# A change to a kernel

A Trainium2 kernel in Tile for eight cores. Each change is traced through the code before it is run; then its result is given, and at the end why.

## The inputs

From the reference program:

~~~python
kernel_name = 'mk_adaln_d1_jaxref_r4_3e8f2e'
~~~

The reference program's inputs, by name, type and shape, before any split over the cores:

~~~text
L0_attn_x: bfloat16 [4, 512, 512]
L0_attn_Wxproj: bfloat16 [257, 512]
L0_attn_Winproj: bfloat16 [128, 512]
L0_attn_Woutproj: bfloat16 [512, 128]
L0_attn_conv_w: bfloat16 [512, 1, 4]
L0_attn_conv_b: bfloat16 [512]
L0_attn_A_log: bfloat16 [128]
L0_attn_D: bfloat16 [512]
L0_ffn_w_router: bfloat16 [2, 512]
L0_ffn_w_fc: bfloat16 [2, 2048, 512]
L0_ffn_w_proj: bfloat16 [2, 512, 2048]
L0_c: bfloat16 [4, 512]
L0_wmod: bfloat16 [512, 3072]
~~~

## The kernel

This version passes the check below.

~~~python
import numpy as np
import concourse.bass as bass
import concourse.tile as tile
from concourse import mybir
from concourse.kernels.custom_comms.mesh import tile_mesh_alltoall_device
from concourse.libnrt import PhysicalAddress, get_dma_mask_from_physical
F32 = mybir.dt.float32
BF16 = mybir.dt.bfloat16
F16 = mybir.dt.float16
I32 = mybir.dt.int32
AF = mybir.ActivationFunctionType
ALU = mybir.AluOpType
ET = mybir.EngineType
L, D, S, H = 512, 512, 128, 2048
T = 256
DT = D // 128
HT = H // 128
NS = 384
EPS = 1e-5
HM_SCALE = 1.0 / 64
PIECES = ((0, 2, 0, 256), (0, 1, 256, 512), (1, 2, 256, 512))
def input_shard_spec():
    b = ("core_a", "core_b")
    return {"L0_attn_x": (b, None, None), "L0_wmod": (None, b + ("hbm",))}
def kernel(tc, ins, outs):
    nc = tc.nc
    out = outs[0]
    g = lambda n: ins["L0_" + n]
    x, cvec, wmod = g("attn_x"), g("c"), g("wmod")
    Wx, Win, Wout = g("attn_Wxproj"), g("attn_Winproj"), g("attn_Woutproj")
    conv_w, conv_b, A_log, Dv = g("attn_conv_w"), g("attn_conv_b"), g("attn_A_log"), g("attn_D")
    w_r, w_fc, w_pj = g("ffn_w_router"), g("ffn_w_fc"), g("ffn_w_proj")
    V, A, G, P, SP = nc.vector, nc.scalar, nc.gpsimd, nc.tensor, nc.sync
    with (
        tc.sbuf_pool(name="sb", bufs=1) as sb,
        tc.sbuf_pool(name="wk", bufs=3) as wk,
        tc.psum_pool(name="ps", bufs=8) as ps,
    ):
        def psum(shape, dt=F32, name="ps"):
            return ps.tile(shape, dt, tag="bank", name=name)
        def st(shape, dt, name):
            return sb.tile(shape, dt, name=name)
        res = [st([128, j1 - j0, hi - lo], BF16, f"res{i}") for i, (j0, j1, lo, hi) in enumerate(PIECES)]
        every = [st([128, 8, j1 - j0, hi - lo], BF16, f"every{i}") for i, (j0, j1, lo, hi) in enumerate(PIECES)]
        with tc.manual_schedule(), nc.allow_non_contiguous_dma(reason="tiny vectors"):
            xh = st([128, 2, D], BF16, "xh")
            xo = st([128, 2, D], BF16, "xo")
            xb = x[0].rearrange("(n p) d -> p n d", p=128)
            SP.dma_start(out=xh[:], in_=xb[:, 0:2, :])
            wsh = st([128, DT, 384], BF16, "wsh")
            SP.dma_start(out=wsh[:], in_=wmod.rearrange("(k p) n -> p k n", p=128))
            half = SP.partition_id() % 2
            SP.dma_start(out=xo[:], in_=xb[:, bass.ds(half * 2, 2), :])
            cw = st([128, DT, 4], BF16, "cw")
            SP.dma_start(out=cw[:], in_=conv_w[:, 0, :].rearrange("(k p) t -> p k t", p=128))
            wd = st([128, DT], BF16, "wd")
            SP.dma_start(out=wd[:], in_=Wx[2 * S].rearrange("(k p) -> p k", p=128))
            tbl = nc.inline_tensor(np.stack([np.zeros((128, 1)), np.ones((128, 1))]).astype(np.float32))
            flag = st([128, 1, 1], F32, "flag")
            SP.dma_start(out=flag[:], in_=tbl[bass.ds(half, 1), :, :].rearrange("a p o -> p a o"))
            cbv = st([128, DT], BF16, "cbv")
            SP.dma_start(out=cbv[:], in_=conv_b.rearrange("(k p) -> p k", p=128))
            wo = st([128, DT, S], BF16, "wo")
            SP.dma_start(out=wo[:], in_=Wout.rearrange("(k p) s -> p k s", p=128))
            dv = st([128, DT], BF16, "dv")
            SP.dma_start(out=dv[:], in_=Dv.rearrange("(k p) -> p k", p=128))
            wrc = st([128, 2, DT], BF16, "wrc")
            SP.dma_start(out=wrc[:], in_=w_r.rearrange("e (k p) -> p e k", p=128))
            al = st([128, 1], BF16, "al")
            SP.dma_start(out=al[:], in_=A_log.rearrange("(p o) -> p o", o=1))
            wfT = st([128, 2, DT, H], BF16, "wfT")
            wpT = st([128, 2, HT, D], BF16, "wpT")
            wxT = st([128, DT, 2 * S], BF16, "wxT")
            winT = st([128, DT, S], BF16, "winT")
            def weight_loads():
                SP.dma_start_transpose(out=wxT[:], in_=Wx[0:2 * S, :])
                SP.dma_start_transpose(out=winT[:], in_=Win[:, :])
                for e in range(2):
                    for c in range(2):
                        SP.dma_start_transpose(out=wfT[:, e, :, c * 1024:(c + 1) * 1024],
                                               in_=w_fc[e, c * 1024:(c + 1) * 1024, :])
                for c in range(2):
                    for e in range(2):
                        SP.dma_start_transpose(out=wpT[:, e, :, c * 256:(c + 1) * 256],
                                               in_=w_pj[e, c * 256:(c + 1) * 256, :])
            ct = st([16, 128], BF16, "ct")
            A.dma_start(out=ct[:], in_=cvec.rearrange("b (k p) -> (b k) p", p=128))
            A.preload_act_table_set("natural_log_exp_and_others")
            silu_e = st([16, 128], F32, "silu_e")
            A.activation(silu_e[:], ct[:], AF.Exp, scale=-1.0)
            A.activation(silu_e[:], silu_e[:], AF.Ln, bias=1.0)
            A.activation(silu_e[:], silu_e[:], AF.Exp, scale=-1.0)
            warm = st([128, 512], BF16, "warm")
            V.memset(warm[:], 0.25)
            iota = st([128, 2, NS], F16, "iota")
            for j in range(2):
                G.iota(iota[:, j, :], pattern=[[1, NS]], base=-128 * j, channel_multiplier=-1,
                       allow_small_or_imprecise_dtypes=True)
            nst = st([128, 2], F32, "nst")
            G.iota(nst[:], pattern=[[-128, 2]], base=NS, channel_multiplier=-1, allow_small_or_imprecise_dtypes=True)
            ones_h = st([128, 128], F16, "ones_h")
            G.memset(ones_h[:], 1.0)
            eps_t = st([128, 1], F32, "eps_t")
            G.memset(eps_t[:], EPS)
            hT = [st([128, L + 3], F16, f"hT{d}") for d in range(DT)]
            for d in range(DT):
                G.memset(hT[d][:, 0:3], 0.0)
            id16 = st([128, 128], F16, "id16")
            V.tensor_scalar(id16[:], iota[:, 0, 0:128], 0.0, None, ALU.is_equal)
            idb = st([128, 128], BF16, "idb")
            V.tensor_copy(idb[:], id16[:])
            po = [psum([128, D], F32, f"po{j}") for j in range(2)]
            def warmup(n, pt=po[1]):
                for i in range(n):
                    P.matmul(pt[:], warm[:, 0:128], warm[:], start=True, stop=True, skip_group_check=True)
            warmup(8)
            sc = st([128, 4, DT], F16, "sc")
            scr = st([16, 128], F16, "scr")
            msend = st([128, 8, 3], F32, "msend")
            mod = st([128, 8, 3], F32, "mod")
            pm = psum([128, 3, 4], F32, "pm")
            def mod_share():
                for m in range(3):
                    for k in range(DT):
                        P.matmul(pm[:, m, :], wsh[:, k, m * 128:(m + 1) * 128], sc[:, :, k], start=k == 0, stop=k == DT - 1)
                for h in range(2):
                    V.tensor_copy(msend[:, h::2, :], pm[:].rearrange("p m b -> p b m"))
                tile_mesh_alltoall_device(tc, mod[:], msend[:], replica_groups=[list(range(8))])
                weight_loads()
            modc = mod[:].rearrange("p r m -> p (r m)")
            sa_, ca_, ga_, sb_, cb_, gb_ = [modc[:, 4 * i:4 * i + 4] for i in range(6)]
            n16 = st([128, 4, D], F16, "n16")
            st6 = st([128, 4, 6], F32, "st6")
            mv1 = [st([128, 2, 2], F32, f"mv1_{i}") for i in range(2)]
            rs1 = [st([128, 2], F32, f"rs1_{i}") for i in range(2)]
            nm1 = [st([128, 1], F32, "nm1")]
            xsrc = lambda j: (xh if j < 2 else xo)[:, j % 2, :]
            def rstd(i):
                A.activation(rs1[i][:], mv1[i][:, :, 1], AF.Ln, bias=eps_t[:])
                A.activation(rs1[i][:], rs1[i][:], AF.Exp, scale=-0.5)
            dk = [st([128, 4, 128], F16, f"dk{d}") for d in range(DT)]
            def taps(eng, d, ks):
                for k in ks:
                    if eng is A:
                        A.activation(dk[d][:, k, :], id16[:], AF.Copy, scale=cwf[:, d, k:k + 1])
                    else:
                        eng.tensor_scalar(dk[d][:, k, :], id16[:], cwf[:, d, k:k + 1], None, ALU.mult)
            def bn(j):
                V.bn_stats(st6[:, j, :], xsrc(j))
            def ag(j):
                V.bn_aggr(mv1[j // 2][:, j % 2, :], st6[:, j, :])
            def norm(j):
                m, r = mv1[j // 2][:, j % 2, 0:1], rs1[j // 2][:, j % 2:j % 2 + 1]
                if j != 1:
                    V.tensor_scalar(n16[:, j, :], xsrc(j), m, r, ALU.subtract, ALU.mult)
                else:
                    A.activation(n16[:, j, :], xsrc(j), AF.Identity, scale=r, bias=nm1[j // 2][:])
            def negmean(i):
                V.scalar_tensor_tensor(nm1[i][:], mv1[i][:, 1, 0:1], -1.0, rs1[i][:, 1:2], ALU.mult, ALU.mult)
            bn(0)
            V.tensor_mul(scr[:], silu_e[:], ct[:])
            pt16 = psum([128, 16], F16, "tpc")
            P.transpose(pt16[:], scr[:], id16[0:16, 0:16])
            bn(1)
            V.tensor_copy(sc[:].rearrange("p b k -> p (b k)"), pt16[:])
            ag(0)
            ag(1)
            rstd(0)
            cwf = st([128, DT, 4], F32, "cwf")
            A.copy(cwf[:], cw[:])
            bn(2)
            mod_share()
            bn(3)
            negmean(0)
            norm(1)
            ag(2)
            ag(3)
            rstd(1)
            norm(0)
            taps(A, 0, (0, 1))
            taps(G, 1, (0, 1, 2, 3))
            wdr = st([128, DT, 128], BF16, "wdr")
            G.tensor_copy(wdr[:], wd[:].unsqueeze(2).to_broadcast([128, DT, 128]))
            cbf = st([128, DT], F32, "cbf")
            G.tensor_copy(cbf[:], cbv[:])
            norm(2)
            norm(3)
            taps(A, 0, (2, 3))
            taps(G, 2, (0, 1, 2, 3))
            xT = st([128, DT, T], BF16, "xT")
            ptx = psum([128, DT, T], BF16, "ptx")
            for d in range(DT):
                for j in range(2):
                    P.transpose(ptx[:, d, j * 128:(j + 1) * 128], xo[:, j, d * 128:(d + 1) * 128], idb[:])
            warmup(6)
            ptt = [psum([128, L], F16, f"tp{d}") for d in range(DT)]
            def tp(j):
                for d in range(DT):
                    P.transpose(ptt[d][:, j * 128:(j + 1) * 128], n16[:, j, d * 128:(d + 1) * 128], id16[:])
            tp(0)
            tp(1)
            warmup(2)
            tp(2)
            tp(3)
            warmup(2)
            for j in range(2):
                P.matmul(po[j][:], idb[:], xo[:, j, :], start=True, stop=False, skip_group_check=True)
            ca1f = st([128, 4], F32, "ca1f")
            V.tensor_scalar(ca1f[:], ca_, 1.0, flag[:, 0, :], ALU.add, ALU.mult)
            sa1f = st([128, 4], F32, "sa1f")
            V.tensor_scalar(sa1f[:], sa_, flag[:, 0, :], None, ALU.mult)
            ca1 = st([128, 4], F32, "ca1")
            V.tensor_scalar(ca1[:], ca_, 1.0, None, ALU.add)
            for d in range(DT):
                for hf in range(2):
                    c_, a_ = (ca1f[:], sa1f[:]) if hf == 0 else (ca1[:], sa_)
                    o = hT[d][:, 3 + hf * T:3 + hf * T + T]
                    i = ptt[d][:, hf * T:(hf + 1) * T]
                    if d % 2 == 0:
                        V.tensor_scalar(o, i, c_[:, d:d + 1], a_[:, d:d + 1], ALU.mult, ALU.add)
                    else:
                        A.activation(o, i, AF.Identity, scale=c_[:, d:d + 1], bias=a_[:, d:d + 1])
            taps(V, 3, (0, 1, 2, 3))
            gsrc = modc.rearrange("p (x y) -> p x y", y=12)[:, :, 8:12]
            g2 = st([128, 2, 4], F32, "g2")
            gab = st([128, 2, 4], F32, "gab")
            gtmp = st([128, 2, 4], F32, "gtmp")
            V.tensor_scalar(g2[:], gsrc, 2.0, None, ALU.mult)
            V.tensor_scalar(gab[:], gsrc, 0.0, 0.5, ALU.is_ge, ALU.subtract)
            V.scalar_tensor_tensor(gtmp[:], g2[:], -1.0, g2[:], ALU.mult, ALU.max)
            V.scalar_tensor_tensor(gab[:], gtmp[:], 0.5, gab[:], ALU.max, ALU.mult)
            ga, gcl = gab[:, 0, :], gab[:, 1, :]
            a_neg = st([128, 1], F32, "a_neg")
            A.activation(a_neg[:], al[:], AF.Exp)
            G.tensor_scalar(a_neg[:], a_neg[:], -1.0, None, ALU.mult)
            gas = st([128, DT], F32, "gas")
            G.tensor_scalar(gas[:], ga, 1.0 / HM_SCALE, None, ALU.mult)
            dg = st([128, DT], F32, "dg")
            G.tensor_mul(dg[:], ga, dv[:])
            wdc = st([128, DT], F32, "wdc")
            G.tensor_sub(wdc[:], wrc[:, 1, :], wrc[:, 0, :])
            R = st([128, DT, 4], F16, "R")
            G.memset(R[:, :, 2], 1.0)
            G.memset(R[:, :, 3], 0.0)
            sb1 = st([128, 8], F32, "sb1")
            G.tensor_copy(sb1[:, 0:4], sb_)
            G.tensor_scalar(sb1[:, 4:8], cb_, 1.0, None, ALU.add)
            wrp = st([128, DT], F32, "wrp")
            G.tensor_mul(wrp[:], sb1[:, 4:8], wdc[:])
            G.tensor_copy(R[:, :, 0], wrp[:])
            G.tensor_sub(R[:, :, 1], wrp[:], R[:, :, 0])
            junk4 = st([128, DT], F32, "junk4")
            G.tensor_mul(junk4[:], sb1[:, 0:4], wdc[:])
            ones_f = st([128, 128], F32, "ones_f")
            G.memset(ones_f[:], 1.0)
            mones = st([128, 128], F16, "mones")
            G.memset(mones[:], -1.0)
            dD = st([128, DT, 128], F16, "dD")
            for d in range(DT):
                G.tensor_scalar(dD[:, d, :], id16[:], dg[:, d:d + 1], None, ALU.mult)
            RD32 = st([128, DT, 2], F32, "RD32")
            RD = st([128, DT, 4], F16, "RD")
            G.tensor_mul(RD32[:, :, 0], wrp[:], dg[:])
            G.tensor_copy(RD32[:, :, 1], dg[:])
            G.tensor_copy(RD[:, :, 0::2], RD32[:])
            G.tensor_sub(RD[:, :, 1::2], RD32[:], RD[:, :, 0::2])
            tri = st([128, 2, 128], F16, "tri")
            trc = st([128, 128], F16, "trc")
            G.tensor_scalar(trc[:], iota[:, 0, 0:128], 0.0, -1.0, ALU.is_ge, ALU.mult)
            for j in range(2):
                G.tensor_scalar(tri[:, j, :], id16[:], nst[:, j:j + 1], None, ALU.mult)
                G.tensor_add(tri[:, j, :], tri[:, j, :], trc[:])
            xc = [[st([128, T], F16, f"xc{d}{i}") for i in range(2)] for d in range(DT)]
            def conv(d, i):
                pt = psum([128, T], F32, "conv")
                for k in range(4):
                    P.matmul(pt[:], dk[d][:, k, :], hT[d][:, i * T + k:i * T + k + T], start=k == 0, stop=k == 3)
                if d % 2 == 0:
                    A.activation(xc[d][i][:], pt[:], AF.Identity, bias=cbf[:, d:d + 1])
                else:
                    V.tensor_scalar(xc[d][i][:], pt[:], cbf[:, d:d + 1], None, ALU.add)
            pB, px = [], []
            bup = [st([128, T], F32, f"bup{i}") for i in range(2)]
            bu = [st([128, T], F32, f"bu{i}") for i in range(2)]
            hs = [st([128, T], F32, f"hs{i}") for i in range(2)]
            wog = st([128, DT, S], F16, "wog")
            def fold_out(ds):
                for d in ds:
                    V.tensor_scalar(wog[:, d, :], wo[:, d, :], gas[:, d:d + 1], None, ALU.mult)
            def projB(i):
                pB.append(psum([128, T], F32, f"pB{i}"))
                for d in range(DT):
                    P.matmul(pB[i][:], wxT[:, d, 0:S], hT[d][:, 3 + i * T:3 + i * T + T], start=d == 0, stop=d == DT - 1)
            def projx(i):
                px.append(psum([128, T], F32, f"px{i}"))
                for d in range(DT):
                    P.matmul(px[i][:], winT[:, d, :], xc[d][i][:], start=d == 0, stop=d == DT - 1)
            conv(0, 0)
            pd = psum([128, L], F32, "pd")
            for d in range(DT):
                P.matmul(pd[:], wdr[:, d, :], hT[d][:, 3:L + 3], start=d == 0, stop=d == DT - 1)
            u = st([128, L], F32, "u")
            conv(1, 0)
            A.activation(u[:], pd[:], AF.Abs)
            A.activation(u[:], u[:], AF.Exp, scale=-1.0)
            A.activation(u[:], u[:], AF.Ln, bias=1.0)
            conv(2, 0)
            conv(3, 0)
            delta = st([128, L], F32, "delta")
            V.scalar_tensor_tensor(delta[:], pd[:], 0.0, u[:], ALU.max, ALU.add)
            dA = st([128, L], F32, "dA")
            A.activation(dA[:], delta[:], AF.Exp, scale=a_neg[:])
            A.copy(xT[:], ptx[:])
            projB(0)
            V.tensor_mul(bup[0][:], delta[:, 0:T], pB[0][:])
            conv(0, 1)
            conv(1, 1)
            projx(0)
            conv(2, 1)
            conv(3, 1)
            V.tensor_mul(bu[0][:], px[0][:], bup[0][:])
            V.tensor_tensor_scan(hs[0][:], dA[:, 0:T], bu[0][:], 0.0, ALU.mult, ALU.add)
            fold_out((0, 1, 2, 3))
            projB(1)
            V.tensor_mul(bup[1][:], delta[:, T:L], pB[1][:])
            projx(1)
            pw = psum([128, D], F16, "tpw")
            for d in range(DT):
                P.transpose(pw[:, d * 128:(d + 1) * 128], wog[:, d, :], id16[:])
            woT = st([128, D], F16, "woT")
            A.copy(woT[:], pw[:])
            V.tensor_mul(bu[1][:], px[1][:], bup[1][:])
            V.tensor_tensor_scan(hs[1][:], dA[:, T:L], bu[1][:], hs[0][:, T - 1:T], ALU.mult, ALU.add)
            pC = psum([128, T], F32, "pC")
            for d in range(DT):
                P.matmul(pC[:], wxT[:, d, S:2 * S], hT[d][:, 3 + T:3 + L], start=d == 0, stop=d == DT - 1)
            hm = st([128, T], F16, "hm")
            V.scalar_tensor_tensor(hm[:], pC[:], HM_SCALE, hs[1][:], ALU.mult, ALU.mult)
            pv = psum([128, 4], F32, "pv")
            for d in range(DT):
                P.matmul(pv[:], wog[:, d, :], R[:, d, :], start=d == 0, stop=d == DT - 1)
            v0 = st([128, 4], F32, "v0")
            A.copy(v0[:], pv[:])
            v32 = st([128, 2], F32, "v32")
            G.tensor_add(v32[:], v0[:, 0::2], v0[:, 1::2])
            vv = st([128, 4], F16, "vv")
            G.tensor_copy(vv[:, 0::2], v32[:])
            G.tensor_sub(vv[:, 1::2], v32[:], vv[:, 0::2])
            sp_ = st([128, 2], F32, "sp_")
            junk5 = st([128, DT], F32, "junk5")
            A.activation(junk5[:], wrp[:], AF.Copy, accum_out=sp_[:, 0:1])
            A.activation(junk5[:], junk4[:], AF.Copy, accum_out=sp_[:, 1:2])
            for j in range(2):
                for d in range(DT):
                    P.matmul(po[j][:, d * 128:(d + 1) * 128], xc[d][1][:, j * 128:(j + 1) * 128], dD[:, d, :],
                             start=False, stop=False, skip_group_check=True)
            qm = psum([128, 2, 4], F32, "qm")
            for j in range(2):
                for d in range(DT):
                    P.matmul(qm[:, j, :], xT[:, d, j * 128:(j + 1) * 128], R[:, d, :], start=d + j == 0, stop=False,
                             skip_group_check=True)
                for d in range(DT):
                    P.matmul(qm[:, j, :], xc[d][1][:, j * 128:(j + 1) * 128], RD[:, d, :], start=False, stop=False,
                             skip_group_check=True)
            pS = psum([128, 2], F32, "pS")
            P.matmul(pS[:], ones_f[:], sp_[:], start=True, stop=True)
            S01 = st([128, 2], F32, "S01")
            A.copy(S01[:], pS[:])
            S0n = st([128, 1], F32, "S0n")
            A.activation(S0n[:], S01[:, 1:2], AF.Copy, scale=-1.0)
            for j in range(2):
                hj = hm[:, j * 128:(j + 1) * 128]
                P.matmul(qm[:, j, :], hj, vv[:], start=False, stop=True, skip_group_check=True)
            for j in range(2):
                P.matmul(po[j][:], hm[:, j * 128:(j + 1) * 128], woT[:], start=False, stop=True, skip_group_check=True)
            wbank = psum([128, 512], F32, "warm2")
            warmup(8, wbank)
            junk = st([128, D], F32, "junk")
            ssq = st([128, 1], F32, "ssq")
            vr = st([128, 3], F32, "vr")
            st2 = st([128, 6], F32, "st2")
            qc = st([128, 2, 4], F32, "qc")
            qs = st([128, 2, 2], F32, "qs")
            sm = st([128, 2], F32, "sm")
            mm = st([128, 1], F32, "mm")
            zc = st([128, 2], F32, "zc")
            V.tensor_copy(qc[:], qm[:])
            V.tensor_add(qs[:], qc[:, :, 0::2], qc[:, :, 1::2])
            V.tensor_scalar(sm[:], qs[:, :, 1], -1.0 / D, None, ALU.mult)
            A.activation(junk[:], po[1][:], AF.Square, accum_out=ssq[:])
            V.bn_stats(st2[:], po[0][:])
            V.tensor_mul(mm[:], sm[:, 1:2], sm[:, 1:2])
            V.bn_aggr(vr[:, 0:2], st2[:])
            V.scalar_tensor_tensor(vr[:, 2:3], ssq[:], 1.0 / D, mm[:], ALU.mult, ALU.subtract)
            V.scalar_tensor_tensor(zc[:], sm[:], S01[:, 0:1], qs[:, :, 0], ALU.mult, ALU.add)
            rs2 = st([128, 2], F32, "rs2")
            A.activation(rs2[:], vr[:, 1:3], AF.Ln, bias=eps_t[:])
            A.activation(rs2[:], rs2[:], AF.Exp, scale=-0.5)
            nm2 = st([128, 2], F32, "nm2")
            z = st([128, 2], F32, "z")
            e1 = st([128, 2], F16, "e1")
            V.tensor_mul(z[:], zc[:], rs2[:])
            V.tensor_mul(nm2[:], sm[:], rs2[:])
            V.tensor_scalar(e1[:], z[:], S0n[:], None, ALU.is_gt)
            n2 = st([128, 2, D], BF16, "n2")
            A.activation(n2[:, 0, :], po[0][:], AF.Identity, scale=rs2[:, 0:1], bias=nm2[:, 0:1])
            pr = psum([128, 3], F32, "rank")
            P.matmul(pr[:, 0:1], tri[:, 0, :], e1[:, 0:1], start=True, stop=True, skip_group_check=True)
            P.matmul(pr[:, 1:2], mones[:], e1[:, 0:1], start=True, stop=False, skip_group_check=True)
            P.matmul(pr[:, 1:2], tri[:, 1, :], e1[:, 1:2], start=False, stop=True, skip_group_check=True)
            P.matmul(pr[:, 2:3], ones_h[:], e1[:, 0:1], start=True, stop=False, skip_group_check=True)
            P.matmul(pr[:, 2:3], ones_h[:], e1[:, 1:2], start=False, stop=True, skip_group_check=True)
            warmup(4, wbank)
            A.activation(n2[:, 1, :], po[1][:], AF.Identity, scale=rs2[:, 1:2], bias=nm2[:, 1:2])
            pos = pr
            perm = st([128, 2, NS], BF16, "perm")
            for j in range(2):
                V.tensor_scalar(perm[:, j, :], iota[:, j, :], pos[:, j:j + 1], None, ALU.is_equal)
            eo_i = st([128, 1], I32, "eo_i")
            h2T = st([128, DT, NS], BF16, "h2T")
            ptg = [psum([128, NS], F32, "gat") for d in range(DT)]
            for j in range(2):
                for d in range(DT):
                    P.matmul(ptg[d][:], n2[:, j, d * 128:(d + 1) * 128], perm[:, j, :], start=j == 0, stop=j == 1)
            for lo, hi in ((0, 128), (128, NS)):
                for d in range(DT):
                    o, i = h2T[:, d, lo:hi], ptg[d][:, lo:hi]
                    if d % 2:
                        V.tensor_scalar(o, i, sb1[:, 4 + d:5 + d], sb1[:, d:d + 1], ALU.mult, ALU.add)
                    else:
                        A.activation(o, i, AF.Identity, scale=sb1[:, 4 + d:5 + d], bias=sb1[:, d:d + 1])
            V.tensor_scalar(eo_i[:], pos[:, 2:3], 128.5, None, ALU.is_gt)
            x1 = st([128, 2, D], F32, "x1")
            A.copy(x1[:, 0, :], po[0][:])
            V.tensor_copy(x1[:, 1, :], po[1][:])
            pw_ = st([128, 2], F32, "pw_")
            A.activation(pw_[:], z[:], AF.Abs, bias=S01[:, 1:2])
            A.activation(pw_[:], pw_[:], AF.Exp, scale=-1.0)
            V.tensor_scalar_add(pw_[:], pw_[:], 1.0)
            V.reciprocal(pw_[:], pw_[:])
            aT = [st([128, HT, 128], BF16, f"aT{b}") for b in range(3)]
            permT = st([128, 3, T], BF16, "permT")
            gb_rep = st([128, DT, 128], F16, "gb_rep")
            G.tensor_copy(gb_rep[:], gcl.unsqueeze(2).to_broadcast([128, DT, 128]))
            gbr = st([128, D], F32, "gbr")
            def fc(pt, e, blk, hts):
                for i, ht in enumerate(hts):
                    for d in range(DT):
                        P.matmul(pt[:, i, :], wfT[:, e, d, ht * 128:(ht + 1) * 128], h2T[:, d, blk * 128:(blk + 1) * 128],
                                 start=d == 0, stop=d == DT - 1)
            pend = []
            def act_end():
                if pend:
                    V.tensor_mul(*pend.pop())
            def act(pt, blk, h4):
                hb = wk.tile([128, 4, 128], BF16, name="hb")
                mx = wk.tile([128, 4, 128], BF16, name="mx")
                A.copy(hb[:], pt[:])
                V.tensor_scalar(mx[:], hb[:], 0.25, None, ALU.mult)
                act_end()
                V.tensor_max(mx[:], mx[:], hb[:])
                pend.append((aT[blk][:, h4 * 4:(h4 + 1) * 4, :], mx[:], hb[:]))
            def proj(pt, e, blk, lo, hi):
                for ht in range(HT):
                    P.matmul(pt[:], aT[blk][:, ht, :], wpT[:, e, ht, lo:hi], start=ht == 0, stop=ht == HT - 1)
            def chosen(fn):
                with tc.If(eo > 0) as cmp:
                    fn(1)
                with cmp.Else():
                    fn(0)
            for e in range(2):
                for h4 in range(HT // 4):
                    pt = psum([128, 4, 128], F32, "fc")
                    fc(pt, e, 2 * e, range(h4 * 4, h4 * 4 + 4))
                    act(pt, 2 * e, h4)
                if e == 0:
                    for b in range(3):
                        pt = psum([128, T], BF16, "tpp")
                        for j in range(2):
                            P.transpose(pt[:, j * 128:(j + 1) * 128], perm[:, j, b * 128:(b + 1) * 128], idb[:])
                        A.copy(permT[:, b, :], pt[:])
            eo = P.value_load(eo_i[0:1, 0:1], min_val=0, max_val=1)
            pts = [psum([128, 4, 128], F32, "fc") for _ in range(4)]
            chosen(lambda e: [fc(pts[h4], e, 1, range(h4 * 4, h4 * 4 + 4)) for h4 in range(4)])
            for h4 in range(4):
                act(pts[h4], 1, h4)
            act_end()
            prow = psum([128, 512], F32, "row_gb")
            for d in range(DT):
                P.matmul(prow[:, d * 128:(d + 1) * 128], gb_rep[:, d, :], id16[:], start=True, stop=True, skip_group_check=True)
            A.copy(gbr[:], prow[:])
            ys = [[st([128, 256], BF16, f"ys{c}{e}") for e in range(2)] for c in range(2)]
            yo = st([128, D], BF16, "yo")
            CS = ((0, 256), (256, 512))
            hts = tuple(range(HT))
            def part(pt, c, e, h):
                lo, hi = CS[c]
                for ht in h:
                    P.matmul(pt[:], aT[2 * e][:, ht, :], wpT[:, e, ht, lo:hi], start=ht == 0, stop=ht == HT - 1)
            def out_e(pt, c, e):
                lo, hi = CS[c]
                V.tensor_mul(ys[c][e][:], pt[:], gbr[:, lo:hi])
            def fin(pts, c, blk):
                lo, hi = CS[c]
                y = yo[:, lo:hi] if blk == 1 else ys[c][blk // 2][:]
                n = (0, 1, 2).index(blk)
                for j in range(2):
                    P.matmul(pts[j][:], permT[:, blk, j * 128:(j + 1) * 128], y, start=n == 0, stop=n == 2)
            def fin_out(pts, c):
                lo, hi = CS[c]
                for j in range(2):
                    r = res[0][:, j, :] if c == 0 else res[1 + j][:, 0, :]
                    V.scalar_tensor_tensor(r, pts[j][:], pw_[:, j:j + 1], x1[:, j, lo:hi], ALU.mult, ALU.add)
            pj = [[psum([128, 256], F32, "pj") for e in range(2)]]
            part(pj[0][0], 0, 0, hts)
            part(pj[0][1], 0, 1, hts)
            out_e(pj[0][0], 0, 0)
            out_e(pj[0][1], 0, 1)
            pto = psum([128, 512], F32, "pj")
            chosen(lambda e: proj(pto, e, 1, 0, 512))
            V.tensor_mul(yo[:], pto[:], gbr[:])
            pj.append([psum([128, 256], F32, "pj") for e in range(2)])
            part(pj[1][0], 1, 0, hts[:8])
            f0 = [psum([128, 256], F32, "fin") for j in range(2)]
            for blk in (0, 1, 2):
                fin(f0, 0, blk)
            fin_out(f0, 0)
            part(pj[1][0], 1, 0, hts[8:])
            out_e(pj[1][0], 1, 0)
            part(pj[1][1], 1, 1, hts[:8])
            f1 = [psum([128, 256], F32, "fin") for j in range(2)]
            fin(f1, 1, 0)
            fin(f1, 1, 1)
            part(pj[1][1], 1, 1, hts[8:])
            out_e(pj[1][1], 1, 1)
            fin(f1, 1, 2)
            fin_out(f1, 1)
        outv = out.rearrange("b (h j p) d -> p (b h) j d", h=2, j=2)
        with tc.collective(replica_groups=[list(range(8))], shared_outs=[e[:] for e in every], sems=len(PIECES)) as cc:
            recv = list(cc.sems)
            for arm in tc.SwitchCoreId([ET.Pool, ET.SP], n=128):
                rank = arm.logical % 8
                if rank == 0:
                    tot = 0
                    for r in range(1, 8):
                        tot += bin(_mask(arm, r, 0)).count("1")
                    cc.wait_entry_barrier(synchronizes=[e[:] for e in every])
                    for i, (j0, j1, lo, hi) in enumerate(PIECES):
                        nc.gpsimd.dma_start(out=outv[:, 0, j0:j1, lo:hi], in_=res[i][:])
                        cc.wait_inc(recv[i], tot, acquire=[every[i][:]])
                        nc.sync.dma_start(out=outv[:, 1:8, j0:j1, lo:hi], in_=every[i][:, 1:8])
                else:
                    pa = _core(arm, 0)
                    for i in range(len(PIECES)):
                        cc.remote_dma(every[i][:, rank], res[i][:], remote_sem=recv[i], pid=pa.pnc, routing_id=pa.rid,
                                      dma_engine_mask=_mask(arm, rank, 0))
def _core(arm, r):
    from concourse.libnrt import logical_to_physical_core_id
    lg = arm.logical - arm.logical % 8 + r
    return PhysicalAddress.from_phys(logical_to_physical_core_id(lg), node_id=arm.pa.node_id)
def _mask(arm, src, dst):
    return get_dma_mask_from_physical(_core(arm, src).phys, _core(arm, dst).phys)
~~~

## The check

Each version is built for the chip and then run in the instruction-level simulator with its race detector on. The run must end, and the outputs must be finite and agree with the reference within bounds. A version can fail by a data race, a semaphore race, a deadlock, NaN or inf, wrong values, a read of memory that it has not written, or a refusal by the build. The simulator fills memory that was never written with NaN and refuses most reads of bytes that still belong to an earlier tile. Tile gives a tile its slot at its first write; tiles of one tag take their slots in the order in which the code first writes them, while other ready work may be reordered; a deadlock over slots is found when the kernel is built.

## Change 1, to the kernel above

~~~diff
--- before.py
+++ after.py
@@ -15,7 +15,9 @@
 T = 256
 DT = D // 128
 HT = H // 128
-NS = 384
+NS = 320
+NC = 384
+BLK = 64
 EPS = 1e-5
 HM_SCALE = 1.0 / 64
 PIECES = ((0, 2, 0, 256), (0, 1, 256, 512), (1, 2, 256, 512))
@@ -92,10 +94,13 @@
             A.activation(silu_e[:], silu_e[:], AF.Exp, scale=-1.0)
             warm = st([128, 512], BF16, "warm")
             V.memset(warm[:], 0.25)
-            iota = st([128, 2, NS], F16, "iota")
-            for j in range(2):
-                G.iota(iota[:, j, :], pattern=[[1, NS]], base=-128 * j, channel_multiplier=-1,
-                       allow_small_or_imprecise_dtypes=True)
+            iota = st([128, 2, NC], F16, "iota")
+            for j in range(2):
+                for c0, c1, s0 in ((0, 128, 0), (128, 256, 192), (256, 320, 128), (320, 384, 128)):
+                    G.iota(iota[:, j, c0:c1], pattern=[[1, c1 - c0]], base=s0 - 128 * j, channel_multiplier=-1,
+                           allow_small_or_imprecise_dtypes=True)
+            tok = st([128, 2], F32, "tok")
+            G.iota(tok[:], pattern=[[128, 2]], base=0, channel_multiplier=1, allow_small_or_imprecise_dtypes=True)
             nst = st([128, 2], F32, "nst")
             G.iota(nst[:], pattern=[[-128, 2]], base=NS, channel_multiplier=-1, allow_small_or_imprecise_dtypes=True)
             ones_h = st([128, 128], F16, "ones_h")
@@ -133,7 +138,6 @@
             st6 = st([128, 4, 6], F32, "st6")
             mv1 = [st([128, 2, 2], F32, f"mv1_{i}") for i in range(2)]
             rs1 = [st([128, 2], F32, f"rs1_{i}") for i in range(2)]
-            nm1 = [st([128, 1], F32, "nm1")]
             xsrc = lambda j: (xh if j < 2 else xo)[:, j % 2, :]
             def rstd(i):
                 A.activation(rs1[i][:], mv1[i][:, :, 1], AF.Ln, bias=eps_t[:])
@@ -151,12 +155,7 @@
                 V.bn_aggr(mv1[j // 2][:, j % 2, :], st6[:, j, :])
             def norm(j):
                 m, r = mv1[j // 2][:, j % 2, 0:1], rs1[j // 2][:, j % 2:j % 2 + 1]
-                if j != 1:
-                    V.tensor_scalar(n16[:, j, :], xsrc(j), m, r, ALU.subtract, ALU.mult)
-                else:
-                    A.activation(n16[:, j, :], xsrc(j), AF.Identity, scale=r, bias=nm1[j // 2][:])
-            def negmean(i):
-                V.scalar_tensor_tensor(nm1[i][:], mv1[i][:, 1, 0:1], -1.0, rs1[i][:, 1:2], ALU.mult, ALU.mult)
+                V.tensor_scalar(n16[:, j, :], xsrc(j), m, r, ALU.subtract, ALU.mult)
             bn(0)
             V.tensor_mul(scr[:], silu_e[:], ct[:])
             pt16 = psum([128, 16], F16, "tpc")
@@ -171,12 +170,11 @@
             bn(2)
             mod_share()
             bn(3)
-            negmean(0)
-            norm(1)
             ag(2)
             ag(3)
             rstd(1)
             norm(0)
+            norm(1)
             taps(A, 0, (0, 1))
             taps(G, 1, (0, 1, 2, 3))
             wdr = st([128, DT, 128], BF16, "wdr")
@@ -216,7 +214,7 @@
                     c_, a_ = (ca1f[:], sa1f[:]) if hf == 0 else (ca1[:], sa_)
                     o = hT[d][:, 3 + hf * T:3 + hf * T + T]
                     i = ptt[d][:, hf * T:(hf + 1) * T]
-                    if d % 2 == 0:
+                    if d % 2 == 0 or (d == 3 and hf == 1):
                         V.tensor_scalar(o, i, c_[:, d:d + 1], a_[:, d:d + 1], ALU.mult, ALU.add)
                     else:
                         A.activation(o, i, AF.Identity, scale=c_[:, d:d + 1], bias=a_[:, d:d + 1])
@@ -264,18 +262,12 @@
             G.tensor_copy(RD32[:, :, 1], dg[:])
             G.tensor_copy(RD[:, :, 0::2], RD32[:])
             G.tensor_sub(RD[:, :, 1::2], RD32[:], RD[:, :, 0::2])
-            tri = st([128, 2, 128], F16, "tri")
-            trc = st([128, 128], F16, "trc")
-            G.tensor_scalar(trc[:], iota[:, 0, 0:128], 0.0, -1.0, ALU.is_ge, ALU.mult)
-            for j in range(2):
-                G.tensor_scalar(tri[:, j, :], id16[:], nst[:, j:j + 1], None, ALU.mult)
-                G.tensor_add(tri[:, j, :], tri[:, j, :], trc[:])
             xc = [[st([128, T], F16, f"xc{d}{i}") for i in range(2)] for d in range(DT)]
             def conv(d, i):
                 pt = psum([128, T], F32, "conv")
                 for k in range(4):
                     P.matmul(pt[:], dk[d][:, k, :], hT[d][:, i * T + k:i * T + k + T], start=k == 0, stop=k == 3)
-                if d % 2 == 0:
+                if d % 2 == 0 or (d == 3 and i == 1):
                     A.activation(xc[d][i][:], pt[:], AF.Identity, bias=cbf[:, d:d + 1])
                 else:
                     V.tensor_scalar(xc[d][i][:], pt[:], cbf[:, d:d + 1], None, ALU.add)
@@ -300,6 +292,7 @@
             for d in range(DT):
                 P.matmul(pd[:], wdr[:, d, :], hT[d][:, 3:L + 3], start=d == 0, stop=d == DT - 1)
             u = st([128, L], F32, "u")
+            fold_out((0, 1, 2, 3))
             conv(1, 0)
             A.activation(u[:], pd[:], AF.Abs)
             A.activation(u[:], u[:], AF.Exp, scale=-1.0)
@@ -310,17 +303,16 @@
             V.scalar_tensor_tensor(delta[:], pd[:], 0.0, u[:], ALU.max, ALU.add)
             dA = st([128, L], F32, "dA")
             A.activation(dA[:], delta[:], AF.Exp, scale=a_neg[:])
-            A.copy(xT[:], ptx[:])
             projB(0)
             V.tensor_mul(bup[0][:], delta[:, 0:T], pB[0][:])
             conv(0, 1)
             conv(1, 1)
             projx(0)
+            V.tensor_mul(bu[0][:], px[0][:], bup[0][:])
+            V.tensor_tensor_scan(hs[0][:], dA[:, 0:T], bu[0][:], 0.0, ALU.mult, ALU.add)
             conv(2, 1)
             conv(3, 1)
-            V.tensor_mul(bu[0][:], px[0][:], bup[0][:])
-            V.tensor_tensor_scan(hs[0][:], dA[:, 0:T], bu[0][:], 0.0, ALU.mult, ALU.add)
-            fold_out((0, 1, 2, 3))
+            A.copy(xT[:], ptx[:])
             projB(1)
             V.tensor_mul(bup[1][:], delta[:, T:L], pB[1][:])
             projx(1)
@@ -346,6 +338,12 @@
             vv = st([128, 4], F16, "vv")
             G.tensor_copy(vv[:, 0::2], v32[:])
             G.tensor_sub(vv[:, 1::2], v32[:], vv[:, 0::2])
+            tri = st([128, 2, 128], F16, "tri")
+            trc = st([128, 128], F16, "trc")
+            G.tensor_scalar(trc[:], iota[:, 0, 0:128], 0.0, -1.0, ALU.is_ge, ALU.mult)
+            for j in range(2):
+                G.tensor_scalar(tri[:, j, :], id16[:], nst[:, j:j + 1], None, ALU.mult)
+                G.tensor_add(tri[:, j, :], tri[:, j, :], trc[:])
             sp_ = st([128, 2], F32, "sp_")
             junk5 = st([128, DT], F32, "junk5")
             A.activation(junk5[:], wrp[:], AF.Copy, accum_out=sp_[:, 0:1])
@@ -369,10 +367,10 @@
             S0n = st([128, 1], F32, "S0n")
             A.activation(S0n[:], S01[:, 1:2], AF.Copy, scale=-1.0)
             for j in range(2):
+                P.matmul(po[j][:], hm[:, j * 128:(j + 1) * 128], woT[:], start=False, stop=True, skip_group_check=True)
+            for j in range(2):
                 hj = hm[:, j * 128:(j + 1) * 128]
                 P.matmul(qm[:, j, :], hj, vv[:], start=False, stop=True, skip_group_check=True)
-            for j in range(2):
-                P.matmul(po[j][:], hm[:, j * 128:(j + 1) * 128], woT[:], start=False, stop=True, skip_group_check=True)
             wbank = psum([128, 512], F32, "warm2")
             warmup(8, wbank)
             junk = st([128, D], F32, "junk")
@@ -384,13 +382,13 @@
             sm = st([128, 2], F32, "sm")
             mm = st([128, 1], F32, "mm")
             zc = st([128, 2], F32, "zc")
+            A.activation(junk[:], po[1][:], AF.Square, accum_out=ssq[:])
+            V.bn_stats(st2[:], po[0][:])
             V.tensor_copy(qc[:], qm[:])
             V.tensor_add(qs[:], qc[:, :, 0::2], qc[:, :, 1::2])
             V.tensor_scalar(sm[:], qs[:, :, 1], -1.0 / D, None, ALU.mult)
-            A.activation(junk[:], po[1][:], AF.Square, accum_out=ssq[:])
-            V.bn_stats(st2[:], po[0][:])
+            V.bn_aggr(vr[:, 0:2], st2[:])
             V.tensor_mul(mm[:], sm[:, 1:2], sm[:, 1:2])
-            V.bn_aggr(vr[:, 0:2], st2[:])
             V.scalar_tensor_tensor(vr[:, 2:3], ssq[:], 1.0 / D, mm[:], ALU.mult, ALU.subtract)
             V.scalar_tensor_tensor(zc[:], sm[:], S01[:, 0:1], qs[:, :, 0], ALU.mult, ALU.add)
             rs2 = st([128, 2], F32, "rs2")
@@ -410,10 +408,10 @@
             P.matmul(pr[:, 1:2], tri[:, 1, :], e1[:, 1:2], start=False, stop=True, skip_group_check=True)
             P.matmul(pr[:, 2:3], ones_h[:], e1[:, 0:1], start=True, stop=False, skip_group_check=True)
             P.matmul(pr[:, 2:3], ones_h[:], e1[:, 1:2], start=False, stop=True, skip_group_check=True)
-            warmup(4, wbank)
+            warmup(2, wbank)
             A.activation(n2[:, 1, :], po[1][:], AF.Identity, scale=rs2[:, 1:2], bias=nm2[:, 1:2])
             pos = pr
-            perm = st([128, 2, NS], BF16, "perm")
+            perm = st([128, 2, NC], BF16, "perm")
             for j in range(2):
                 V.tensor_scalar(perm[:, j, :], iota[:, j, :], pos[:, j:j + 1], None, ALU.is_equal)
             eo_i = st([128, 1], I32, "eo_i")
@@ -421,7 +419,7 @@
             ptg = [psum([128, NS], F32, "gat") for d in range(DT)]
             for j in range(2):
                 for d in range(DT):
-                    P.matmul(ptg[d][:], n2[:, j, d * 128:(d + 1) * 128], perm[:, j, :], start=j == 0, stop=j == 1)
+                    P.matmul(ptg[d][:], n2[:, j, d * 128:(d + 1) * 128], perm[:, j, 0:NS], start=j == 0, stop=j == 1)
             for lo, hi in ((0, 128), (128, NS)):
                 for d in range(DT):
                     o, i = h2T[:, d, lo:hi], ptg[d][:, lo:hi]
@@ -430,6 +428,13 @@
                     else:
                         A.activation(o, i, AF.Identity, scale=sb1[:, 4 + d:5 + d], bias=sb1[:, d:d + 1])
             V.tensor_scalar(eo_i[:], pos[:, 2:3], 128.5, None, ALU.is_gt)
+            posc = st([128, 2], F32, "posc")
+            V.tensor_copy(posc[:], pos[:, 0:2])
+            nd = st([128, 1], F32, "nd")
+            V.tensor_scalar(nd[:], pos[:, 2:3], 128.0, None, ALU.subtract)
+            V.tensor_mul(nd[:], nd[:], nd[:])
+            ext_i = st([128, 1], I32, "ext_i")
+            V.tensor_scalar(ext_i[:], nd[:], 64.0 * 64.0 + 0.5, None, ALU.is_gt)
             x1 = st([128, 2, D], F32, "x1")
             A.copy(x1[:, 0, :], po[0][:])
             V.tensor_copy(x1[:, 1, :], po[1][:])
@@ -438,52 +443,53 @@
             A.activation(pw_[:], pw_[:], AF.Exp, scale=-1.0)
             V.tensor_scalar_add(pw_[:], pw_[:], 1.0)
             V.reciprocal(pw_[:], pw_[:])
-            aT = [st([128, HT, 128], BF16, f"aT{b}") for b in range(3)]
+            COL = ((0, 128), (128, 128), (256, 64))
+            aT = [st([128, HT, w], BF16, f"aT{b}") for b, (_, w) in enumerate(COL)]
             permT = st([128, 3, T], BF16, "permT")
             gb_rep = st([128, DT, 128], F16, "gb_rep")
             G.tensor_copy(gb_rep[:], gcl.unsqueeze(2).to_broadcast([128, DT, 128]))
             gbr = st([128, D], F32, "gbr")
-            def fc(pt, e, blk, hts):
+            def fc(pt, e, h, w, hts):
                 for i, ht in enumerate(hts):
                     for d in range(DT):
-                        P.matmul(pt[:, i, :], wfT[:, e, d, ht * 128:(ht + 1) * 128], h2T[:, d, blk * 128:(blk + 1) * 128],
+                        P.matmul(pt[:, i * w:(i + 1) * w], wfT[:, e, d, ht * 128:(ht + 1) * 128], h(d),
                                  start=d == 0, stop=d == DT - 1)
             pend = []
             def act_end():
                 if pend:
                     V.tensor_mul(*pend.pop())
-            def act(pt, blk, h4):
-                hb = wk.tile([128, 4, 128], BF16, name="hb")
-                mx = wk.tile([128, 4, 128], BF16, name="mx")
+            def act(pt, out):
+                hb = wk.tile([128, 512], BF16, name="hb")
+                mx = wk.tile([128, 512], BF16, name="mx")
                 A.copy(hb[:], pt[:])
                 V.tensor_scalar(mx[:], hb[:], 0.25, None, ALU.mult)
                 act_end()
                 V.tensor_max(mx[:], mx[:], hb[:])
-                pend.append((aT[blk][:, h4 * 4:(h4 + 1) * 4, :], mx[:], hb[:]))
-            def proj(pt, e, blk, lo, hi):
-                for ht in range(HT):
-                    P.matmul(pt[:], aT[blk][:, ht, :], wpT[:, e, ht, lo:hi], start=ht == 0, stop=ht == HT - 1)
+                pend.append((out, mx[:], hb[:]))
             def chosen(fn):
                 with tc.If(eo > 0) as cmp:
                     fn(1)
                 with cmp.Else():
                     fn(0)
+            def flat(a):
+                return a.rearrange("p h t -> p (h t)")
+            hcol = lambda b: (lambda d: h2T[:, d, COL[b][0]:COL[b][0] + COL[b][1]])
             for e in range(2):
                 for h4 in range(HT // 4):
-                    pt = psum([128, 4, 128], F32, "fc")
-                    fc(pt, e, 2 * e, range(h4 * 4, h4 * 4 + 4))
-                    act(pt, 2 * e, h4)
+                    pt = psum([128, 512], F32, "fc")
+                    fc(pt, e, hcol(e), 128, range(h4 * 4, h4 * 4 + 4))
+                    act(pt, flat(aT[e][:, h4 * 4:(h4 + 1) * 4, :]))
                 if e == 0:
-                    for b in range(3):
+                    for b, c0 in enumerate((0, 128, 256)):
                         pt = psum([128, T], BF16, "tpp")
                         for j in range(2):
-                            P.transpose(pt[:, j * 128:(j + 1) * 128], perm[:, j, b * 128:(b + 1) * 128], idb[:])
+                            P.transpose(pt[:, j * 128:(j + 1) * 128], perm[:, j, c0:c0 + 128], idb[:])
                         A.copy(permT[:, b, :], pt[:])
             eo = P.value_load(eo_i[0:1, 0:1], min_val=0, max_val=1)
-            pts = [psum([128, 4, 128], F32, "fc") for _ in range(4)]
-            chosen(lambda e: [fc(pts[h4], e, 1, range(h4 * 4, h4 * 4 + 4)) for h4 in range(4)])
-            for h4 in range(4):
-                act(pts[h4], 1, h4)
+            pts = [psum([128, 512], F32, "fc") for _ in range(2)]
+            chosen(lambda e: [fc(pts[i], e, hcol(2), BLK, range(i * 8, i * 8 + 8)) for i in range(2)])
+            for i in range(2):
+                act(pts[i], flat(aT[2][:, i * 8:(i + 1) * 8, :]))
             act_end()
             prow = psum([128, 512], F32, "row_gb")
             for d in range(DT):
@@ -496,44 +502,100 @@
             def part(pt, c, e, h):
                 lo, hi = CS[c]
                 for ht in h:
-                    P.matmul(pt[:], aT[2 * e][:, ht, :], wpT[:, e, ht, lo:hi], start=ht == 0, stop=ht == HT - 1)
+                    P.matmul(pt[:], aT[e][:, ht, :], wpT[:, e, ht, lo:hi], start=ht == 0, stop=ht == HT - 1)
+            def part_o(pt, e, lo, hi):
+                for ht in hts:
+                    q = ht % 2 * BLK
+                    P.matmul(pt[q:q + BLK, :], aT[2][:, ht, :], wpT[:, e, ht, lo:hi], start=ht < 2, stop=ht >= HT - 2,
+                             skip_group_check=True)
             def out_e(pt, c, e):
                 lo, hi = CS[c]
                 V.tensor_mul(ys[c][e][:], pt[:], gbr[:, lo:hi])
             def fin(pts, c, blk):
                 lo, hi = CS[c]
-                y = yo[:, lo:hi] if blk == 1 else ys[c][blk // 2][:]
-                n = (0, 1, 2).index(blk)
+                y = yo[:, lo:hi] if blk == 2 else ys[c][blk][:]
                 for j in range(2):
-                    P.matmul(pts[j][:], permT[:, blk, j * 128:(j + 1) * 128], y, start=n == 0, stop=n == 2)
+                    P.matmul(pts[j][:], permT[:, blk, j * 128:(j + 1) * 128], y, start=blk == ORD[c][0], stop=blk == ORD[c][2])
             def fin_out(pts, c):
                 lo, hi = CS[c]
                 for j in range(2):
                     r = res[0][:, j, :] if c == 0 else res[1 + j][:, 0, :]
                     V.scalar_tensor_tensor(r, pts[j][:], pw_[:, j:j + 1], x1[:, j, lo:hi], ALU.mult, ALU.add)
-            pj = [[psum([128, 256], F32, "pj") for e in range(2)]]
-            part(pj[0][0], 0, 0, hts)
-            part(pj[0][1], 0, 1, hts)
-            out_e(pj[0][0], 0, 0)
-            out_e(pj[0][1], 0, 1)
-            pto = psum([128, 512], F32, "pj")
-            chosen(lambda e: proj(pto, e, 1, 0, 512))
-            V.tensor_mul(yo[:], pto[:], gbr[:])
-            pj.append([psum([128, 256], F32, "pj") for e in range(2)])
-            part(pj[1][0], 1, 0, hts[:8])
+            ORD = ((0, 1, 2), (0, 2, 1))
+            def proj_e(c, e, h=hts, pt=None):
+                pt = psum([128, 256], F32, "pj") if pt is None else pt
+                part(pt, c, e, h)
+                if h[-1] == HT - 1:
+                    out_e(pt, c, e)
+                return pt
+            def proj_o(c):
+                lo, hi = CS[c]
+                pt = psum([128, 256], F32, "pj")
+                chosen(lambda e: part_o(pt, e, lo, hi))
+                V.tensor_mul(yo[:, lo:hi], pt[:], gbr[:, lo:hi])
+            proj_e(0, 0)
+            proj_e(0, 1)
+            proj_o(0)
+            p10 = proj_e(1, 0, hts[:8])
+            ext = nc.values_load(ext_i[0:1, 0:1], engines=[ET.PE, ET.Activation, ET.DVE], min_val=0, max_val=1)
+            with tc.If(ext > 0):
+                xs = st([128, 2], F32, "xs")
+                xa = st([128, 2], F32, "xa")
+                xe = st([128, 2], F32, "xe")
+                bad = st([128, 2], F32, "bad")
+                V.tensor_add(xa[:], posc[:], tok[:])
+                V.tensor_scalar(xs[:], xa[:], -2.0, 127.0 + 192.0, ALU.mult, ALU.add)
+                V.tensor_copy(xe[:], e1[:])
+                V.tensor_mul(xs[:], xs[:], xe[:])
+                V.tensor_add(xs[:], xs[:], xa[:])
+                V.tensor_scalar(xs[:], xs[:], 192.0, None, ALU.subtract)
+                V.tensor_scalar(bad[:], xs[:], 0.0, None, ALU.is_ge)
+                V.tensor_scalar(xs[:], xs[:], tok[:, 0:1], None, ALU.subtract)
+                permX = st([128, 2, BLK], BF16, "permX")
+                for j in range(2):
+                    V.tensor_scalar(permX[:, j, :], iota[:, 0, 0:BLK], xs[:, j:j + 1], None, ALU.is_equal)
+                hX = st([128, DT, BLK], BF16, "hX")
+                ptgX = psum([128, DT, BLK], F32, "gatX")
+                for d in range(DT):
+                    pt = ptgX[:, d, :]
+                    for j in range(2):
+                        P.matmul(pt, n2[:, j, d * 128:(d + 1) * 128], permX[:, j, :], start=j == 0, stop=j == 1)
+                    V.tensor_scalar(hX[:, d, :], pt, sb1[:, 4 + d:5 + d], sb1[:, d:d + 1], ALU.mult, ALU.add)
+                aX = st([128, HT, BLK], BF16, "aX")
+                ptx2 = [psum([128, 512], F32, "fcX") for _ in range(2)]
+                chosen(lambda e: [fc(ptx2[i], e, lambda d: hX[:, d, :], BLK, range(i * 8, i * 8 + 8)) for i in range(2)])
+                for i in range(2):
+                    act(ptx2[i], flat(aX[:, i * 8:(i + 1) * 8, :]))
+                    act_end()
+                ptp = psum([BLK, T], BF16, "tpX")
+                for j in range(2):
+                    P.transpose(ptp[:, j * 128:(j + 1) * 128], permX[:, j, :], idb[:])
+                pTX = st([BLK, T], BF16, "pTX")
+                V.tensor_copy(pTX[:], ptp[:])
+                pyX = psum([BLK, D], F32, "pjX")
+                chosen(lambda e: [P.matmul(pyX[:], aX[:, ht, :], wpT[:, e, ht, :], start=ht == 0, stop=ht == HT - 1)
+                                  for ht in range(HT)])
+                yX = st([BLK, D], BF16, "yX")
+                V.tensor_mul(yX[:], pyX[:], gbr[0:BLK, :])
+                pb = st([128, 2], F32, "pb")
+                V.tensor_mul(pb[:], pw_[:], bad[:])
+                V.tensor_sub(pw_[:], pw_[:], pb[:])
+                for j in range(2):
+                    pt = ptx2[j]
+                    P.matmul(pt[:], pTX[:, j * 128:(j + 1) * 128], yX[:], start=True, stop=True)
+                    V.scalar_tensor_tensor(x1[:, j, :], pt[:], pb[:, j:j + 1], x1[:, j, :], ALU.mult, ALU.add)
             f0 = [psum([128, 256], F32, "fin") for j in range(2)]
-            for blk in (0, 1, 2):
+            for blk in ORD[0]:
                 fin(f0, 0, blk)
             fin_out(f0, 0)
-            part(pj[1][0], 1, 0, hts[8:])
-            out_e(pj[1][0], 1, 0)
-            part(pj[1][1], 1, 1, hts[:8])
+            proj_e(1, 0, hts[8:], p10)
+            proj_o(1)
+            p11 = proj_e(1, 1, hts[:8])
             f1 = [psum([128, 256], F32, "fin") for j in range(2)]
             fin(f1, 1, 0)
+            fin(f1, 1, 2)
+            proj_e(1, 1, hts[8:], p11)
             fin(f1, 1, 1)
-            part(pj[1][1], 1, 1, hts[8:])
-            out_e(pj[1][1], 1, 1)
-            fin(f1, 1, 2)
             fin_out(f1, 1)
         outv = out.rearrange("b (h j p) d -> p (b h) j d", h=2, j=2)
         with tc.collective(replica_groups=[list(range(8))], shared_outs=[e[:] for e in every], sems=len(PIECES)) as cc:
~~~

### Trace

1. The diff in order.
- Constants: `NS` 384→320, new `NC = 384`, `BLK = 64`.
- `iota` is built from four column runs per `j`; new `tok`; `nst` has base 320.
- `nm1` and `negmean` go; `norm(1)` moves to the vector engine and later.
- Some d=3 affines change engine; `tri`/`trc` move later on gpsimd; `fold_out` moves earlier; `A.copy(xT...)` and the first scan move.
- po and qm closing matmuls swap; statistics are reordered; `warmup(2, wbank)`.
- `perm` keeps 384 columns; `ptg`, `h2T` have 320. New `posc`, `nd`, `ext_i`.
- `aT` widths are 128,128,64; `fc`, `act` work on flat [128,512]; the overflow uses two banks.
- `part_o`, `proj_e`, `proj_o`, `ORD`, and a three-engine `tc.If(ext > 0)` with nested `chosen`.

2. Slot arithmetic. `tri` at token t=128j+m gives pos = e·(320−t) − (ones up to m, including those of block 0 when j=1). `perm` matches `s0 + c − 128j − p` with pos, so slot = t + pos. A zero with r zeros before it gets slot r; the k-th one gets 320−k. With n0+n1=256 < 320, no two tokens share a slot. Columns 0–127 hold slots 0–127, 128–255 hold 192–319, and 256–319 and 320–383 both hold 128–191. All integers stay below 2048, exact in fp16. `id16` and `trc` use columns 0–127 at j=0, still c−p.

3. Do 320 slots cover every token? With n0=192, zeros fill 0–191 and ones 256–319, all under the right expert. n1=192 mirrors it: 128–319. Beyond that tokens fall in the other expert's columns; `nd` = (n1−128)², and `> 4096.5` is true exactly from |n1−128|=65. The branch is taken precisely when needed.

4. The duplicated columns. Is the overflow added twice? `part_o` puts even `ht` on partitions 0–63 and odd `ht` on 64–127 (`q = ht % 2 * BLK`). `permT[:, 2, :]` comes from `perm[:, j, 256:384]`, so rows r and r+64 name the same slot, and `fin` adds the two half sums. Each half is counted once.

5. Accumulation bits in `part_o`. The first trip, ht=0, starts on partitions 0–63, ht=1 on 64–127; ht=8 only adds; ht=14, 15 stop. The Trainium skill's PSUM page makes the cleared region bank × written quadrants, so the ht=1 start clears quadrants 2–3 and leaves ht=0's bits. The bank is shared by different column tiles, which the same page permits; both have K=128, so no row tiles differ. M=64 at start partition 64 is an allowed position.

6. Shapes of the main path. `ptg` is 320·4=1280 bytes, one bank. `h2T` is written over (0,128) and (128,320) and read by `hcol` up to 256+64=320. `fc` with w=128 fills 4·128=512; with w=64 fills 8·64=512. `flat(aT[2][:, 0:8, :])` is 512 wide, contiguous. `act` therefore has equal extents. Parameter `out` in `act` is local; `outv` still uses the outer one. Groups inside one bank finish before the next start, so clearing bits costs nothing.

7. Removed and moved reads. `nm1` has no reader left; `norm(1)` reads `rs1[0]`, written by `rstd(0)` before `mod_share()`. `fold_out` needs `gas` and `wo`, both written in earlier code. `tri` is written before `pr`. `xT` is still copied before the qm matmuls. The two closing groups go to different banks. `mm` still follows `sm`, and `vr[:, 2:3]` follows both.

8. Could holding `ptx` longer exhaust the eight banks? At the worst, before conv(3,1): po0, po1, ptx, pB0, conv(0,1), conv(1,1), px0, conv(2,1) = 8. The next slot comes from pB0, released by `bup[0]`, which needs only `delta` and pB0; or from conv(0,1), released on scalar. Neither waits on conv(3,1). Bu0 and the scan now precede later work on vector, but need `px[0]` from `xc[d][0]` only, all evacuated earlier. No cycle. At conv(0,0): po1, po0, ptx, four ptt plus conv = 8, and `pd` takes a ptt bank freed by the affines, as its own operands require.

9. Excess branch arithmetic. `xa` = slot. For e=1 `xs` becomes (319−2s)+s = 319−s; for e=0 it stays s. After −192, `bad` is xs≥0: zeros at s≥192, ones at s≤127. After subtracting `tok[:, 0:1]` = p, compare with `iota[:, 0, 0:BLK]` = c−p: c = excess index, at most 255−192 = 63. This holds for j=1 too, since p, not t, is subtracted. The expert is `eo`, right since n1>192 means 1 and n1<64 means 0. Then `pw_` loses `pb` and x1 gains pb·y: a misplaced token's wrong main result is weighted zero.

10. Banks and sync inside the branch: p10, ptgX, two ptx2, ptp, pyX = 6 of 8. Earlier `pj` tiles are released by vector multiplies issued before the branch. `pend` is empty at entry, by the `act_end()` after the overflow. Vector reads ptgX d=0 while PE would write d=1 in the same bank; same-bank pairs of two engines are serialized by the framework. Transposes give [64,128] bf16 into [64,256]; `pTX` K=64 with `yX` [64,512] matches `ptx2[j]`.

11. Are engines and registers consistent? The branch holds only PE, scalar and vector instructions, and `values_load` names those three; `chosen` inside holds PE work and `eo` was loaded on PE. Scalar does only copies there. `iota`, `n2`, `e1`, `gbr` are written unconditionally earlier. `x1` and `pw_` are complete before the branch and modified in place, so a skipped branch leaves valid bytes. Tiles first written inside are read only inside. How nested branches are lowered is not among the printed lines.

12. Vector operands: `nd` and `posc` each read one PSUM input; the x1 update reads one PSUM and one SBUF input, all starting at partition 0. SBUF change: +256+512+2048+512+1024−2048−512 = 1792 bytes plus a few small tiles; the large tensors sum to roughly 160 KiB, far under the limit.

13. Tail. `f0` takes blocks 0,1,2 with start 0 and stop 2; `yo[:, 0:256]` comes from `proj_o(0)`. `f1` goes 0,2,1 with start 0, stop 1; `yo[:, 256:512]` comes from `proj_o(1)` before `fin(f1, 1, 2)`, and `ys[1][1]` from `proj_e(1, 1, hts[8:], p11)` before the last. p10 keeps its bank across the branch, start only at ht=0, stop at 15.

14. Weighing. No fault was found. The riskiest access is the split accumulation in `part_o`, closed by `start=ht < 2` on separate quadrants and the doubled columns (320, 384, 128). What remains is the nested conditional's lowering. The forecast is a pass.

Verdict before the run: it passes the check (chance of passing: 82 in 100).

### Result

The version passed the check.

## Why change 1 passed

A near version deadlocked:

~~~text
concourse.bass_interp.DeadlockException: Deadlock detected!
Tile gatX_1117 (needed by I-1100, BassTileConditionalBlock from kernel.py::541) is waiting for a slot of tag 'bank' of pool 'ps' (bufs=8); only 1 of that tag's slots is held (by pj_1079), but this control-flow block can't start until as many are free as its body uses.
If the tiles on a line above must be live at the same time, raise bufs= for their tag or give some of them another tag.
Core 0, ins I-1329, InstMatmult from kernel.py::518 deadlocked waiting for instruction I-1100, BassTileConditionalBlock from kernel.py::541 to start in instruction I-1329
[cut]
~~~

From that version to this one:

~~~diff
--- before.py
+++ after.py
@@ -556,9 +556,10 @@
                     V.tensor_scalar(permX[:, j, :], iota[:, 0, 0:BLK], xs[:, j:j + 1], None, ALU.is_equal)
                 hX = st([128, DT, BLK], BF16, "hX")
-                for d in range(DT):
-                    pt = psum([128, BLK], F32, "gatX")
+                ptgX = psum([128, DT, BLK], F32, "gatX")
+                for d in range(DT):
+                    pt = ptgX[:, d, :]
                     for j in range(2):
-                        P.matmul(pt[:], n2[:, j, d * 128:(d + 1) * 128], permX[:, j, :], start=j == 0, stop=j == 1)
-                    V.tensor_scalar(hX[:, d, :], pt[:], sb1[:, 4 + d:5 + d], sb1[:, d:d + 1], ALU.mult, ALU.add)
+                        P.matmul(pt, n2[:, j, d * 128:(d + 1) * 128], permX[:, j, :], start=j == 0, stop=j == 1)
+                    V.tensor_scalar(hX[:, d, :], pt, sb1[:, 4 + d:5 + d], sb1[:, d:d + 1], ALU.mult, ALU.add)
                 aX = st([128, HT, BLK], BF16, "aX")
                 ptx2 = [psum([128, 512], F32, "fcX") for _ in range(2)]
@@ -581,5 +582,5 @@
                 V.tensor_sub(pw_[:], pw_[:], pb[:])
                 for j in range(2):
-                    pt = psum([128, D], F32, "finX")
+                    pt = ptx2[j]
                     P.matmul(pt[:], pTX[:, j * 128:(j + 1) * 128], yX[:], start=True, stop=True)
                     V.scalar_tensor_tensor(x1[:, j, :], pt[:], pb[:, j:j + 1], x1[:, j, :], ALU.mult, ALU.add)
~~~

The easiest place to break was PSUM slot demand in the body of `with tc.If(ext > 0):`. All PSUM tiles share tag `bank` with 8 slots, and `p10 = proj_e(1, 0, hts[:8])` stays open across the block because `proj_e(1, 0, hts[8:], p10)` finishes it afterwards. That leaves 7.

The deciding rule comes from the message: the block "can't start until as many are free as its body uses". The near version allocated `gatX` in each of four `d` trips, two `fcX`, `tpX`, `pjX` and two `finX`: ten tiles, though their lifetimes do not all overlap. The message shows one slot held, by `pj_1079`, and the conditional block `I-1100` unable to start. Seven free was therefore too few, and `I-1329`, a matmul, waited for the block. By the diff's line counts, line 541 is `with tc.If(ext > 0):` and line 518 is the `P.matmul` in `fin`, whose calls the code writes after the block.

This version writes `ptgX = psum([128, DT, BLK], F32, "gatX")`, 4·64·4 = 1024 bytes, half a bank, and reuses `pt = ptx2[j]`. The body then takes 1 + 2 + 1 + 1 = 5 slots, and 5 ≤ 7. Reuse is sound because `act` has already copied both `ptx2` banks out.

Counting every tile, the first edit alone gives 7 and the second alone 8 (both not run). The deadlock arose at build, so no program reached a chip.

The trace in hindsight. The forecast was right. Step 10 decided it: "6 of 8" recounts as one held bank plus five in the body. It counted tiles without stating that the block needs its five free before it starts; the near version's message supplies that rule.

Step 8 is false in "need `px[0]` from `xc[d][0]` only": `bu[0]` also reads `bup[0]`, and the scan reads `dA`. Both are written earlier, so its conclusion stands.

Step 11's open point, the lowering of nested conditionals, rested on unprinted lines; the pass settles that it builds. Whether the check's inputs took the `ext` branch is not printed, so the run need not confirm step 9's arithmetic, which recounts correctly.

To carry over. When PSUM tiles are added inside a Tile conditional and a tile that its body does not use is held open across the block, count every tile of the tag that the body first writes, loop trips included, and compare that with the slots left beside the held tiles, because the block then starts only when that many are free.
